# A change to a kernel

A Trainium2 kernel in Tile. Each change is traced through the code before it is run; then its result is given, and at the end why.

## The inputs

From the reference program:

~~~python
kernel_name = 'mk_xattn_seq_d2_seqx_r4_f3f353'
~~~

The reference program's inputs, by name, type and shape:

~~~text
x: float32 [8, 100, 512]
ctx_2048: float32 [8, 361, 512]
L0_xattn_w_q: float32 [512, 512]
L0_xattn_w_k: float32 [512, 512]
L0_xattn_w_v: float32 [512, 512]
L0_xattn_w_o: float32 [512, 512]
L0_xattn_alpha: float32 []
L1_xattn_ln1_scale: float32 [512]
L1_xattn_ln1_offset: float32 [512]
L1_xattn_wq1: float32 [512, 2048]
L1_xattn_bq1: float32 [2048]
L1_xattn_wk1: float32 [512, 2048]
L1_xattn_bk1: float32 [2048]
L1_xattn_wv1: float32 [512, 2048]
L1_xattn_bv1: float32 [2048]
L1_xattn_wo1: float32 [2048, 512]
L1_xattn_bo1: float32 [512]
L1_xattn_bias_k1: float32 [1, 1, 16, 128]
L1_xattn_bias_v1: float32 [1, 1, 16, 128]
L1_xattn_ln2_scale: float32 [512]
L1_xattn_ln2_offset: float32 [512]
L1_xattn_wq2: float32 [512, 2048]
L1_xattn_bq2: float32 [2048]
L1_xattn_wk2: float32 [512, 2048]
L1_xattn_bk2: float32 [2048]
L1_xattn_wv2: float32 [512, 2048]
L1_xattn_bv2: float32 [2048]
L1_xattn_wo2: float32 [2048, 512]
L1_xattn_bo2: float32 [512]
L1_xattn_bias_k2: float32 [1, 1, 16, 128]
L1_xattn_bias_v2: float32 [1, 1, 16, 128]
L1_xattn_ln_mlp_scale: float32 [512]
L1_xattn_ln_mlp_offset: float32 [512]
L1_xattn_w_fc1: float32 [512, 2048]
L1_xattn_b_fc1: float32 [2048]
L1_xattn_w_fc2: float32 [2048, 512]
L1_xattn_b_fc2: float32 [512]
~~~

## The kernel

This version passes the check below.

~~~python
import math
from contextlib import ExitStack
import concourse.bass as bass
import concourse.tile as tile
from concourse import mybir
from concourse.masks import make_identity
from concourse._compat import with_exitstack
F32 = mybir.dt.float32
AF = mybir.ActivationFunctionType
ALU = mybir.AluOpType
AX = mybir.AxisListType
PSUM = bass.MemoryType.PSUM
DRAM = bass.MemoryType.DRAM
B, L, S, D = 8, 100, 361, 512
H, K, F = 16, 128, 2048
P = 128
DT = D // P
S1 = S + 1
TS = S - 2 * P
QB = 2
NQ = QB * L
R = H * L
NG = 3
HEADS = ((0, 6), (6, 12), (12, 16))
ROWS = ((0, 576), (576, 1088), (1088, 1600))
PAIRS = ((64, 320), (576, 832), (1088, 1344))
WHOLE = ((0, 5), (5, 10), (10, 16))
LONE = 64
GWIDTH = 576
KH = 181
B11, B21, B22, T1, T2, T3, T4 = range(7)
LN_EPS = 1e-5
W_SLOTS, V_SLOTS, C_SLOTS, P_SLOTS = 6, 2, 3, 5
class Ring:
    def __init__(self, pool, shape, tag, slots, fill):
        self.pool, self.shape, self.tag, self.slots, self.fill = pool, shape, tag, slots, fill
        self.order, self.left, self.tiles, self.next = [], {}, {}, 0
    def plan(self, key):
        if key not in self.left:
            self.order.append(key)
            self.left[key] = 0
        self.left[key] += 1
    def issue(self):
        while self.next < len(self.order):
            if self.next >= self.slots and self.left[self.order[self.next - self.slots]]:
                return
            key = self.order[self.next]
            name = "_".join(map(str, key))
            self.tiles[key] = self.pool.tile(self.shape, F32, tag=self.tag, name=name)
            self.fill(key, self.tiles[key])
            self.next += 1
    def used(self, key):
        self.left[key] -= 1
        if not self.left[key]:
            del self.tiles[key]
@with_exitstack
def two_cross_attentions(ctx: ExitStack, tc: tile.TileContext, a: dict, out: bass.AP):
    nc = tc.nc
    const = ctx.enter_context(tc.tile_pool(name="const", bufs=1))
    wpool = ctx.enter_context(tc.tile_pool(name="w", bufs=W_SLOTS))
    vpool = ctx.enter_context(tc.tile_pool(name="v", bufs=V_SLOTS))
    cpool = ctx.enter_context(tc.tile_pool(name="c", bufs=C_SLOTS))
    opool = ctx.enter_context(tc.tile_pool(name="o", bufs=1))
    work = ctx.enter_context(tc.tile_pool(name="work", bufs=2))
    small = ctx.enter_context(tc.tile_pool(name="small", bufs=6))
    dram = ctx.enter_context(tc.tile_pool(name="scratch", bufs=1, space=DRAM))
    ps_s = ctx.enter_context(tc.tile_pool(name="ps_s", bufs=3, space=PSUM))
    ps_t = ctx.enter_context(tc.tile_pool(name="ps_t", bufs=2, space=PSUM))
    ps_mm = ctx.enter_context(tc.tile_pool(name="ps_mm", bufs=3, space=PSUM))
    def psum(pool, shape, name):
        return pool.tile(shape, F32, tag=pool.name, name=name)
    cTd = [dram.tile([P, 7 * 2 * KH], F32, tag=f"cTd{b}", name=f"cTd{b}") for b in range(B)]
    wkd = {}
    for l in range(2):
        for p in range(H // 2):
            wkd[l, p] = dram.tile([P, 2 * D], F32, tag=f"wkd{l}_{p}", name=f"wkd{l}_{p}")
    sbd, pbd = {}, {}
    for l in range(2):
        for b in range(B):
            sbd[l, b] = dram.tile([1, R], F32, tag=f"sbd{l}_{b}", name=f"sbd{l}_{b}")
            pbd[l, b] = dram.tile([1, R], F32, tag=f"pbd{l}_{b}", name=f"pbd{l}_{b}")
    def rows_of(ap):
        return ap.rearrange("(c p) n -> p c n", p=P)
    def fill_w(key, t):
        kind = key[0]
        if kind in ("wq", "wqe", "wkr", "wv"):
            l, p = key[1], key[-1]
            name = {"wq": "wq", "wqe": "wq", "wkr": "wk", "wv": "wv"}[kind]
            src = rows_of(a[f"L1_xattn_{name}{l + 1}"][:, p * 2 * K : (p + 1) * 2 * K])
        elif kind == "wkT":
            if key[2] == 0:
                return
            nc.sync.dma_start(out=t, in_=wkd[key[1], key[3]])
            return
        elif kind == "wo":
            l, _, c, half = key[1:]
            src = a[f"L1_xattn_wo{l + 1}"][half * 1024 : (half + 1) * 1024, c * P : (c + 1) * P]
            src = src.rearrange("(h p) n -> p h n", p=P)
        elif kind == "f1":
            src = rows_of(a["L1_xattn_w_fc1"][:, key[2] * 256 : (key[2] + 1) * 256])
        elif kind == "f2":
            c, half = key[2:]
            src = a["L1_xattn_w_fc2"][half * 1024 : (half + 1) * 1024, c * P : (c + 1) * P]
            src = src.rearrange("(h p) n -> p h n", p=P)
        else:
            return
        nc.sync.dma_start(out=t.rearrange("p (c n) -> p c n", c=src.shape[1]), in_=src)
    def fill_ctx(key, t):
        src = a["ctx_2048"][key[2]]
        nc.sync.dma_start(out=t[:, :2, :], in_=src[: 2 * P].rearrange("(c p) n -> p c n", p=P))
        nc.sync.dma_start(out=t[:TS, 2, :], in_=src[2 * P :])
    def fill_cT(key, t):
        if key[1] >= 0:
            nc.sync.dma_start(out=t.rearrange("p u c s -> p (u c s)"), in_=cTd[key[2]])
    rings = {
        "ctx": Ring(cpool, [P, 3, D], "ctx", C_SLOTS, fill_ctx),
        "cT": Ring(cpool, [P, 7, 2, KH], "cT", C_SLOTS, fill_cT),
        "w": Ring(wpool, [P, 1024], "w", W_SLOTS, fill_w),
        "v": Ring(vpool, [P, 1024], "v", V_SLOTS, fill_w),
    }
    def w4(key):
        return rings["w"].tiles[key].rearrange("p (c n) -> p c n", c=DT)
    def w8(key):
        return rings["w"].tiles[key].rearrange("p (h n) -> p h n", h=8)
    def w2(key):
        return rings["w"].tiles[key].rearrange("p (h n) -> p h n", h=2)
    units = []
    def unit(fn, *keys):
        return fn, keys
    def emit():
        for _, keys in units:
            for ring, key in keys:
                rings[ring].plan(key)
        for ring in rings.values():
            ring.issue()
        for fn, keys in units:
            fn()
            for ring, key in keys:
                rings[ring].used(key)
                rings[ring].issue()
    Z = const.tile([P, DT, QB, R], F32, tag="Z", name="Z")
    zf = Z.rearrange("p c b r -> p (c b r)")
    def carve(i):
        return zf[:, i * 2048 : (i + 1) * 2048].rearrange("p (c n) -> p c n", c=DT)
    wq0, wk0, wqk, wv0, wo0, woT = (carve(i) for i in range(6))
    qT0 = zf[:, :3200].rearrange("p (c n) -> p c n", c=DT)
    wvo = carve(2)
    q0s = zf[:, 8192 : 8192 + 1600].rearrange("p (c n) -> p c n", c=2)
    xs = [const.tile([L, D], F32, tag=f"x{b}", name=f"x{b}") for b in range(B)]
    for c in range(DT):
        rows = slice(c * P, (c + 1) * P)
        nc.sync.dma_start(out=wq0[:, c, :], in_=a["L0_xattn_w_q"][rows])
        nc.scalar.dma_start(out=wk0[:, c, :], in_=a["L0_xattn_w_k"][rows])
    for b in range(B):
        (nc.sync, nc.scalar)[b % 2].dma_start(out=xs[b], in_=a["x"][b])
    ident = const.tile([P, P], F32, tag="ident", name="ident")
    make_identity(nc, ident)
    alpha = const.tile([P, 1], F32, tag="alpha", name="alpha")
    nc.scalar.dma_start(out=alpha, in_=a["L0_xattn_alpha"].partition_broadcast(P))
    VA = ("bq1", "bk1", "bias_k1", "bv1", "bias_v1", "b_fc1")
    VC = ("bq2", "bk2", "bias_k2", "bv2", "bias_v2")
    VB = ("ln1_scale", "ln1_offset", "ln2_scale", "ln2_offset", "ln_mlp_scale", "ln_mlp_offset")
    VB += ("bo1", "bo2", "b_fc2")
    def rows_tile(names, n, i):
        t = zf[: len(names) * n, 12288 + i * P : 12288 + (i + 1) * P]
        for i, v in enumerate(names):
            v = a["L1_xattn_" + v]
            v = v.rearrange("o t h k -> (o t h) k") if len(v.shape) == 4 else v.rearrange("(h k) -> h k", k=P)
            nc.scalar.dma_start(out=t[i * n : (i + 1) * n, :], in_=v)
        return t
    rows_a = rows_tile(VA, H, 0)
    rows_c = rows_tile(VC, H, 1)
    rows_b = rows_tile(VB, DT, 2)
    vecs = const.tile([P, len(VA) + len(VC), H], F32, tag="vecs", name="vecs")
    vec_b = const.tile([P, len(VB), DT], F32, tag="vec_b", name="vec_b")
    vec = {v: vecs[:, i, :] for i, v in enumerate(VA + VC)}
    dv = const.tile([P, 2, H], F32, tag="dv", name="dv")
    dq = const.tile([P, 2, H], F32, tag="dq", name="dq")
    ones = const.tile([P, 1], F32, tag="ones", name="ones")
    nc.gpsimd.memset(ones, 1.0)
    E = const.tile([P, 2, DT, H], F32, tag="E", name="E")
    e0 = const.tile([H, 2], F32, tag="e0", name="e0")
    half = const.tile([L, 1], F32, tag="half", name="half")
    nc.gpsimd.memset(half, -0.5)
    mv = const.tile([L, B, 2], F32, tag="mv", name="mv")
    rstd = const.tile([L, B], F32, tag="rstd", name="rstd")
    ps_ = [const.tile([P, 3 * P], F32, tag=f"p{i}", name=f"p{i}") for i in range(P_SLOTS)]
    for t in ps_:
        nc.gpsimd.memset(t[:, S:], 0.0)
    def vectors():
        for names, t, n, dst in (
            (VA, rows_a, H, vecs[:, : len(VA), :]),
            (VC, rows_c, H, vecs[:, len(VA) :, :]),
            (VB, rows_b, DT, vec_b),
        ):
            m = len(names) * n
            pv = psum(ps_mm, [P, m], "pv")
            nc.tensor.transpose(pv, t, ident[:m, :m])
            nc.vector.tensor_copy(dst.rearrange("p n h -> p (n h)"), pv)
        for l in range(2):
            n = l + 1
            nc.vector.tensor_tensor(dv[:, l, :], vec[f"bias_v{n}"], vec[f"bv{n}"], ALU.subtract)
            nc.vector.tensor_tensor(dq[:, l, :], vec[f"bias_k{n}"], vec[f"bk{n}"], ALU.subtract)
            nc.vector.tensor_tensor(dq[:, l, :], dq[:, l, :], vec[f"bq{n}"], ALU.mult)
            pe = psum(ps_mm, [H, 1], f"pe{l}")
            nc.tensor.matmul(pe, dq[:, l, :], ones, start=True, stop=True)
            nc.vector.tensor_scalar(e0[:, l : l + 1], pe, 1.0 / math.sqrt(K), None, ALU.mult)
    count = [0]
    evacs = [0]
    def evacuate(dst, src):
        evacs[0] += 1
        if evacs[0] % 2:
            nc.vector.tensor_copy(dst, src)
        else:
            nc.scalar.copy(dst, src)
    def bias_score(i, rows, nsb):
        nc.gpsimd.tensor_copy(ps_[i % P_SLOTS][:rows, S:S1], nsb)
    def exps(i, sc, rows, n, nsb):
        p = ps_[i % P_SLOTS]
        nm = small.tile([P, 1], F32, tag="nm", name=f"nm_{i}")
        den = small.tile([P, 1], F32, tag="den", name=f"den_{i}")
        nc.vector.tensor_scalar(
            p[:rows, :S], sc[:rows, :S], -1.0, nsb, ALU.mult, ALU.min, accum_out=nm[:rows]
        )
        nc.scalar.activation(
            p[:rows, :n], p[:rows, :n], AF.Exp, bias=nm[:rows], scale=-1.0, accum_out=den[:rows]
        )
        return den
    def normalise(i, den, rows, n):
        p = ps_[i % P_SLOTS]
        rden = small.tile([P, 1], F32, tag="rden", name=f"rden_{i}")
        nc.vector.reciprocal(rden[:rows], den[:rows])
        nc.gpsimd.tensor_scalar(p[:rows, :n], p[:rows, :n], rden[:rows], 1.0, ALU.mult, ALU.mult)
    def transposed(i, rows, dst):
        p = ps_[i % P_SLOTS]
        pt = psum(ps_t, [P, 3, P], f"ppt_{i}")
        for k in range(3):
            nc.tensor.transpose(pt[:, k, :rows], p[:rows, k * P : (k + 1) * P], ident[:rows, :rows])
        evacuate(dst, pt[:, :, :rows])
    def ln_stats(b):
        st = small.tile([L, 6], F32, tag="stats", name=f"stats_{b}")
        nc.vector.bn_stats(st, xs[b])
        nc.vector.bn_aggr(mv[:, b, :], st)
        var = small.tile([L, 1], F32, tag="var", name=f"var_{b}")
        nc.vector.tensor_scalar(var, mv[:, b, 1:2], LN_EPS, None, ALU.add)
        nc.gpsimd.tensor_tensor(rstd[:, b : b + 1], var, half, ALU.pow)
    xT = opool.tile([P, DT, B * L], F32, tag="o", name="xT")
    def first():
        nc.scalar.dma_start(out=wv0, in_=rows_of(a["L0_xattn_w_v"]))
        nc.scalar.dma_start(out=wo0, in_=rows_of(a["L0_xattn_w_o"]))
        pqk = [psum(ps_mm if m < 3 else ps_s, [P, D], f"pqk_{m}") for m in range(DT)]
        for c in range(DT):
            for m in range(DT):
                nc.tensor.matmul(
                    pqk[m], wq0[:, c, m * P : (m + 1) * P], wk0[:, c, :], start=(c == 0), stop=(c == DT - 1)
                )
        for m in range(DT):
            nc.scalar.mul(wqk[:, m, :], pqk[m], 1.0 / math.sqrt(D))
        for c in range(DT):
            for hf in range(2):
                pt = psum(ps_t, [P, 4 * L], f"px_{c}_{hf}")
                for n in range(4):
                    nc.tensor.transpose(
                        pt[:, n * L : (n + 1) * L], xs[4 * hf + n][:, c * P : (c + 1) * P], ident[:L, :L]
                    )
                nc.vector.tensor_copy(xT[:, c, hf * 4 * L : (hf + 1) * 4 * L], pt)
        vectors()
        for m in range(DT):
            for hf in range(2):
                cols = slice(hf * 4 * L, (hf + 1) * 4 * L)
                ps = psum(ps_mm, [P, 4 * L], f"pq0_{m}_{hf}")
                for c in range(DT):
                    nc.tensor.matmul(
                        ps, wqk[:, c, m * P : (m + 1) * P], xT[:, c, cols], start=(c == 0), stop=(c == DT - 1)
                    )
                nc.vector.tensor_copy(qT0[:, m, cols], ps)
        for c in range(DT):
            ps = psum(ps_mm, [P, D], f"pwoT_{c}")
            for r in range(DT):
                nc.tensor.transpose(ps[:, r * P : (r + 1) * P], wo0[:, r, c * P : (c + 1) * P], ident)
            nc.scalar.copy(woT[:, c, :], ps)
        nc.gpsimd.tensor_tensor(q0s, qT0[:, :2, :], qT0[:, 2:, :], ALU.add)
        for m in range(DT):
            ps = psum(ps_mm, [P, D], f"pvo_{m}")
            for c in range(DT):
                nc.tensor.matmul(
                    ps, wv0[:, c, m * P : (m + 1) * P], woT[:, c, :], start=(c == 0), stop=(c == DT - 1)
                )
            nc.scalar.copy(wvo[:, m, :], ps)
    def ctx_transposed(b):
        ct, cx = rings["cT"].tiles["cT", -1, b], rings["ctx"].tiles["ctx", -1, b]
        nc.gpsimd.memset(ct[:, B22, :, KH - 1 :], 0.0)
        nc.gpsimd.memset(ct[:, T3, :, KH - 1 :], 0.0)
        for c in (2, 3, 0, 1):
            ps = psum(ps_mm, [P, S], f"pcT_{b}_{c}")
            for t in range(3):
                w = TS if t == 2 else P
                nc.tensor.transpose(ps[:, t * P : t * P + w], cx[:w, t, c * P : (c + 1) * P], ident[:w, :w])
            left, right, n = ps[:, :KH], ps[:, KH:], S - KH
            if c >= 2:
                nc.scalar.copy(ct[:, B21, c - 2, :], left)
                nc.scalar.copy(ct[:, B22, c - 2, :n], right)
            else:
                nc.scalar.copy(ct[:, B11, c, :], left)
                nc.vector.tensor_tensor(ct[:, T3, c, :n], right, ct[:, B22, c, :n], ALU.subtract)
        nc.vector.tensor_tensor(ct[:, T2], ct[:, B11], ct[:, T3], ALU.subtract)
        nc.vector.tensor_tensor(ct[:, T1], ct[:, B22], ct[:, T2], ALU.subtract)
        nc.vector.tensor_tensor(ct[:, T4], ct[:, B21], ct[:, T2], ALU.subtract)
        nc.sync.dma_start(out=cTd[b], in_=ct.rearrange("p u c s -> p (u c s)"))
    def plain_scores(sc, ct, q1, q2, q12):
        rows = q1.shape[2]
        for off, blocks in ((0, ((q1, B11), (q2, B21))), (KH, ((q1, T3), (q12, B22)))):
            n = 0
            for q, blk in blocks:
                for c in range(2):
                    nc.tensor.matmul(
                        sc[:rows, off : off + KH], q[:, c, :], ct[:, blk, c, :], start=(n == 0), stop=(n == 3)
                    )
                    n += 1
    den0 = {}
    def l0_scores(b):
        i = count[0]
        count[0] += 1
        ct = rings["cT"].tiles["cT", -1, b]
        sc = psum(ps_s, [P, 2 * KH], f"sc0_{b}")
        cols = slice(b * L, (b + 1) * L)
        plain_scores(sc, ct, qT0[:, :2, cols], qT0[:, 2:, cols], q0s[:, :, cols])
        den0[b] = i, exps(i, sc, L, S, None)
    def l0_out(b):
        i, den = den0.pop(b)
        normalise(i, den, L, S)
        cx = rings["ctx"].tiles["ctx", -1, b]
        pT = work.tile([P, 3, GWIDTH], F32, tag="pT", name=f"pT0_{b}")
        transposed(i, L, pT[:, :, :L])
        xc = work.tile([P, DT, L], F32, tag="h", name=f"xc_{b}")
        ps = psum(ps_mm, [P, DT, L], f"pxc_{b}")
        for c in range(DT):
            for t in range(3):
                w = TS if t == 2 else P
                nc.tensor.matmul(
                    ps[:, c, :], cx[:w, t, c * P : (c + 1) * P], pT[:w, t, :L], start=(t == 0), stop=(t == 2)
                )
        nc.scalar.copy(xc, ps)
        ps = psum(ps_mm, [L, D], f"pd0_{b}")
        for c in range(DT):
            nc.tensor.matmul(ps, xc[:, c, :], wvo[:, c, :], start=(c == 0), stop=(c == DT - 1))
        nc.vector.scalar_tensor_tensor(xs[b], ps, alpha[:L], xs[b], ALU.mult, ALU.add)
        ln_stats(b)
    def key0(kind, b):
        return kind, (kind, -1, b)
    def layer0_units(aside):
        res = [unit(first)]
        res.append(unit(lambda: ctx_transposed(0), key0("ctx", 0), key0("cT", 0)))
        for b in range(B):
            res.append(unit(lambda b=b: l0_scores(b), key0("cT", b)))
            if b + 1 < B:
                res.append(unit(lambda b=b: ctx_transposed(b + 1), key0("ctx", b + 1), key0("cT", b + 1)))
            res.append(unit(lambda b=b: l0_out(b), key0("ctx", b)))
            res += aside[2 * b : 2 * b + 2]
        return res
    hTs = {}
    def normed(n, q, c):
        if c == 0:
            if n < 2:
                hTs[n, q] = work.tile([P, DT, NQ], F32, tag="hT", name=f"hT_{n}_{q}", bufs=1)
            elif q % 2 == 0:
                t = cpool.tile([P, 7 * 2 * KH], F32, tag="cT", name=f"hT_{n}_{q}")
                t = t[:, : DT * 2 * NQ].rearrange("p (c n) -> p c n", c=DT)
                for i in range(2):
                    hTs[n, q + i] = t[:, :, i * NQ : (i + 1) * NQ]
                hTs["mlp", q // 2] = t
            for j in range(QB):
                b = q * QB + j
                h = work.tile([L, D], F32, tag="h", name=f"h_{n}_{b}")
                nc.vector.tensor_scalar(
                    h, xs[b], mv[:, b, 0:1], rstd[:, b : b + 1], ALU.subtract, ALU.mult
                )
                hTs["rows", j] = h
        pt = psum(ps_t, [P, NQ], f"ph_{n}_{q}_{c}")
        for j in range(QB):
            nc.tensor.transpose(
                pt[:, j * L : (j + 1) * L], hTs["rows", j][:, c * P : (c + 1) * P], ident[:L, :L]
            )
        nc.vector.tensor_scalar(
            hTs[n, q][:, c, :], pt, vec_b[:, 2 * n, c : c + 1], vec_b[:, 2 * n + 1, c : c + 1], ALU.mult, ALU.add
        )
    def bias_keys(l, p):
        w = w4(("wqe", l, p))
        tmp = w4(("tmp", l, p))
        n = l + 1
        cols = slice(p * 2 * K, (p + 1) * 2 * K)
        dk = work.tile([P, 2, 2 * K], F32, tag="h", name=f"dk_{l}_{p}")
        nc.sync.dma_start(
            out=dk[:, 0, :],
            in_=a[f"L1_xattn_bias_k{n}"].rearrange("o t h k -> (o t h k)")[cols].partition_broadcast(P),
        )
        nc.sync.dma_start(out=dk[:, 1, :], in_=a[f"L1_xattn_bk{n}"][cols].partition_broadcast(P))
        nc.gpsimd.tensor_tensor(dk[:, 0, :], dk[:, 0, :], dk[:, 1, :], ALU.subtract)
        for c in range(DT):
            nc.gpsimd.tensor_tensor(tmp[:, c, :], w[:, c, :], dk[:, 0, :], ALU.mult)
        e = small.tile([P, DT, 2], F32, tag="e", name=f"e_{l}_{p}", bufs=2)
        nc.vector.tensor_reduce(e, tmp.rearrange("p c (h k) -> p c h k", h=2), AX.X, ALU.add)
        nc.vector.tensor_scalar(E[:, l, :, 2 * p : 2 * p + 2], e, 1.0 / math.sqrt(K), None, ALU.mult)
    nsbs = {}
    def bias_scores(l, q):
        hT = hTs[l, q]
        ps = psum(ps_mm, [H, NQ], f"psb_{l}_{q}")
        for c in range(DT):
            nc.tensor.matmul(ps, E[:, l, c, :], hT[:, c, :], start=(c == 0), stop=(c == DT - 1))
        sT = work.tile([H, NQ], F32, tag="sT", name=f"sT_{l}_{q}", bufs=1)
        nc.vector.tensor_scalar(sT, ps, e0[:, l : l + 1], -1.0, ALU.add, ALU.mult)
        nsb = work.tile([P, QB, 13], F32, tag="nsb", name=f"nsb_{l}_{q}")
        for j in range(QB):
            d = sbd[l, q * QB + j]
            nc.sync.dma_start(
                out=d.rearrange("o (h t) -> (o h) t", h=H), in_=sT[:, j * L : (j + 1) * L]
            )
            d = d.rearrange("o r -> (o r)")
            with nc.allow_non_contiguous_dma(reason="one number per partition"):
                nc.sync.dma_start(out=nsb[:LONE, j, 0:1], in_=d[:LONE].rearrange("(t p) -> p t", p=LONE))
                nc.sync.dma_start(out=nsb[:, j, 1:], in_=d[LONE:].rearrange("(t p) -> p t", p=P))
        nsbs[l, q] = nsb
    def wk_transposed(l, p):
        raw, wkT = w4(("wkr", l, p)), w2(("wkT", l, 0, p))
        for j in range(2):
            pt = psum(ps_t, [P, D], f"pwk_{l}_{p}_{j}")
            for c in range(DT):
                nc.tensor.transpose(pt[:, c * P : (c + 1) * P], raw[:, c, j * K : (j + 1) * K], ident)
            evacuate(wkT[:, j, :], pt)
        nc.sync.dma_start(out=wkd[l, p], in_=rings["w"].tiles["wkT", l, 0, p])
    qs = {}
    def queries(l, q, h):
        w = w4(("wq", l, q, h // 2))
        ps = psum(ps_mm, [P, NQ], f"pq_{l}_{q}_{h}")
        for c in range(DT):
            nc.tensor.matmul(
                ps,
                w[:, c, (h % 2) * K : (h % 2 + 1) * K],
                hTs[l, q][:, c, :],
                start=(c == 0),
                stop=(c == DT - 1),
            )
        qs[h] = work.tile([P, NQ], F32, tag="q", name=f"q_{l}_{q}_{h}", bufs=3)
        nc.vector.tensor_scalar(
            qs[h], ps, vec[f"bq{l + 1}"][:, h : h + 1], 1.0 / math.sqrt(K), ALU.add, ALU.mult
        )
    def wide_queries(l, q, h):
        w = w2(("wkT", l, q, h // 2))
        for c2 in range(2):
            ps = psum(ps_mm, [P, 2, NQ], f"pqw_{l}_{q}_{h}_{c2}")
            for c in range(2):
                cc = 2 * c2 + c
                nc.tensor.matmul(
                    ps[:, c, :], w[:, h % 2, cc * P : (cc + 1) * P], qs[h], start=True, stop=True
                )
            evacuate(
                Z[:, 2 * c2 : 2 * c2 + 2, :, h * L : (h + 1) * L],
                ps.rearrange("p c (b t) -> p c b t", b=QB),
            )
    pTs, dens, sums = {}, {}, {}
    def lone_tile(l, q, j):
        i = count[0]
        count[0] += 1
        nsb = nsbs[l, q][:LONE, j, 0:1]
        bias_score(i, LONE, nsb)
        both = work.tile([P, 2, LONE], F32, tag="sums", name=f"both_{l}_{q}_{j}")
        nc.gpsimd.tensor_tensor(both, Z[:, :2, j, :LONE], Z[:, 2:, j, :LONE], ALU.add)
        sc = psum(ps_s, [P, 2 * KH], f"sc_{l}_{q}_{j}")
        plain_scores(sc, rings["cT"].tiles["cT", l, q * QB + j], Z[:, :2, j, :LONE], Z[:, 2:, j, :LONE], both)
        dens[l, q, j, 0] = i, exps(i, sc, LONE, S1, nsb), LONE
    def pair_sums(l, q, j, r):
        a1, a2 = Z[:, :, j, r : r + P], Z[:, :, j, r + P : r + 2 * P]
        t = work.tile([P, 3, 2, P], F32, tag="sums", name=f"sums_{l}_{q}_{j}_{r}")
        nc.gpsimd.tensor_tensor(t[:, 0], a2[:, :2, :], a2[:, 2:, :], ALU.add)
        nc.gpsimd.tensor_tensor(t[:, 1], t[:, 0], a1[:, :2, :], ALU.subtract)
        nc.gpsimd.tensor_tensor(t[:, 2], a1[:, 2:, :], t[:, 1], ALU.subtract)
        nc.gpsimd.tensor_tensor(a2[:, :2, :], a2[:, :2, :], a1[:, :2, :], ALU.subtract)
        sums[l, q, j, r] = {
            "A11": a1[:, :2, :], "A12": a1[:, 2:, :], "A22": a2[:, 2:, :],
            "S1": t[:, 0], "S2": t[:, 1], "S3": a2[:, :2, :], "S4": t[:, 2],
        }
    state = {}
    def product(ps, a, blk, first):
        st = state["now"]
        for c in range(2):
            nc.tensor.matmul(
                ps[:, :KH],
                st["a"][a][:, c, :],
                st["ct"][:, blk, c, :],
                start=(first and c == 0),
                stop=(c == 1),
                skip_group_check=not first,
            )
    def pair_part(l, q, j, r, part):
        key = l, q, j, r
        if part == 0:
            st = {"a": sums.pop(key), "ct": rings["cT"].tiles["cT", l, q * QB + j]}
            state[key] = st
            k = (r - LONE) // P + 1
            st["nsb"] = [nsbs[l, q][:, j, k + n : k + n + 1] for n in range(2)]
            st["i"] = [count[0], count[0] + 1]
            count[0] += 2
            st["p"] = [ps_[i % P_SLOTS] for i in st["i"]]
        st = state["now"] = state[key]
        p, n = st["p"], S - KH
        if part == 0:
            st["x"] = psum(ps_s, [P, KH], f"sx_{l}_{q}_{j}_{r}")
            product(st["x"], "A11", B11, True)
            nc.scalar.copy(p[0][:, :KH], st["x"])
            st["z"] = psum(ps_s, [P, KH], f"sz_{l}_{q}_{j}_{r}")
            product(st["z"], "S1", T1, True)
            nc.scalar.copy(p[1][:, KH:S], st["z"][:, :n])
        elif part == 1:
            product(st["x"], "S2", T2, False)
            nc.scalar.copy(p[0][:, KH:S], st["x"][:, :n])
            product(st["z"], "S4", B22, False)
            for m in range(2):
                nc.gpsimd.tensor_scalar(p[m][:, S:S1], st["nsb"][m], -1.0, 1.0, ALU.mult, ALU.mult)
            nc.vector.tensor_tensor(p[0][:, KH:S], st["z"][:, :n], p[0][:, KH:S], ALU.add)
        elif part == 2:
            product(st["x"], "S3", T3, False)
            y = psum(ps_s, [P, KH], f"sy_{l}_{q}_{j}_{r}")
            product(y, "A12", B21, True)
            nc.vector.tensor_tensor(p[1][:, KH:S], st["x"][:, :n], p[1][:, KH:S], ALU.add)
            nc.vector.tensor_tensor(p[0][:, :KH], y, p[0][:, :KH], ALU.add)
            pair_exps(key, 0)
        else:
            product(st["x"], "A22", T4, False)
            nc.scalar.copy(p[1][:, :KH], st["x"])
            pair_exps(key, 1)
    def pair_exps(key, m):
        l, q, j, r = key
        st = state[key]
        p, i = st["p"][m], st["i"][m]
        nm = small.tile([P, 1], F32, tag="nm", name=f"nm_{i}")
        den = small.tile([P, 1], F32, tag="den", name=f"den_{i}")
        nc.vector.tensor_reduce(nm, p[:, :S1], AX.X, ALU.max, negate=True)
        nc.scalar.activation(p[:, :S1], p[:, :S1], AF.Exp, bias=nm, accum_out=den)
        dens[l, q, j, r + m * P] = i, den, P
    def row_tile_normed(l, q, j, r):
        i, den, rows = dens[l, q, j, r]
        normalise(i, den, rows, S1)
    def row_tile_transposed(l, q, g, j, r):
        i, _, rows = dens.pop((l, q, j, r))
        r0, r1 = ROWS[g]
        if r == r0:
            pTs[l, q, g, j] = work.tile([P, 3, GWIDTH], F32, tag="pT", name=f"pT_{l}_{q}_{g}_{j}")
        transposed(i, rows, pTs[l, q, g, j][:, :, r - r0 : r - r0 + rows])
        if r + rows == r1:
            b = q * QB + j
            nc.sync.dma_start(out=pbd[l, b][:, r0:r1], in_=pTs[l, q, g, j][TS : TS + 1, 2, : r1 - r0])
    def mixed(l, q, g, j, c, r0, r1):
        cx = rings["ctx"].tiles["ctx", l, q * QB + j]
        ps = psum(ps_mm, [P, r1 - r0], f"pc_{l}_{q}_{g}_{j}_{c}_{r0}")
        pT = pTs[l, q, g, j][:, :, r0 - ROWS[g][0] : r1 - ROWS[g][0]]
        for k in range(3):
            w = TS if k == 2 else P
            nc.tensor.matmul(ps, cx[:w, k, c * P : (c + 1) * P], pT[:w, k, :], start=(k == 0), stop=(k == 2))
        evacuate(Z[:, c, j, r0:r1], ps)
    oTs, pbs = {}, {}
    def bias_probs(l, q, g):
        h0, h1 = WHOLE[g]
        t = work.tile([P, QB, 600], F32, tag="pb", name=f"pb_{l}_{q}_{g}", bufs=1)
        for j in range(QB):
            src = pbd[l, q * QB + j].rearrange("o r -> (o r)")[h0 * L : h1 * L]
            nc.sync.dma_start(out=t[:, j, : (h1 - h0) * L], in_=src.partition_broadcast(P))
        pbs[l, q] = t, h0
    def head_out(l, q, h):
        if (l, q) not in oTs:
            oTs[l, q] = opool.tile([P, H, NQ], F32, tag="o", name=f"oT_{l}_{q}")
        w = rings["v"].tiles["wv", l, q, h // 2].rearrange("p (c n) -> p c n", c=DT)
        t, h0 = pbs[l, q]
        add = t[:, :, (h - h0) * L : (h - h0 + 1) * L]
        nc.gpsimd.tensor_scalar(add, add, dv[:, l, h : h + 1], 1.0, ALU.mult, ALU.mult)
        ps = psum(ps_mm, [P, NQ], f"po_{l}_{q}_{h}")
        for c in range(DT):
            nc.tensor.matmul(
                ps,
                w[:, c, (h % 2) * K : (h % 2 + 1) * K],
                Z[:, c, :, h * L : (h + 1) * L],
                start=(c == 0),
                stop=(c == DT - 1),
            )
        nc.vector.scalar_tensor_tensor(
            oTs[l, q][:, h, :].rearrange("p (b t) -> p b t", b=QB),
            ps.rearrange("p (b t) -> p b t", b=QB),
            vec[f"bv{l + 1}"][:, h : h + 1],
            add,
            ALU.add,
            ALU.add,
        )
    ys = {}
    def attn_out(l, q, c):
        if c == 0:
            ys[l, q] = work.tile([P, DT, NQ], F32, tag="y", name=f"y_{l}_{q}", bufs=1)
        ps = psum(ps_mm, [P, NQ], f"pwo_{l}_{q}_{c}")
        for h in range(H):
            w = w8(("wo", l, q, c, h // 8))
            nc.tensor.matmul(ps, w[:, h % 8, :], oTs[l, q][:, h, :], start=(h == 0), stop=(h == H - 1))
        nc.scalar.activation(ys[l, q][:, c, :], ps, AF.Identity, bias=vec_b[:, 6 + l, c : c + 1])
    def back(y, off, b, then):
        ps = psum(ps_t, [L, D], f"pb_{b}")
        for c in range(DT):
            nc.tensor.transpose(ps[:, c * P : (c + 1) * P], y[:, c, off : off + L], ident)
        nc.vector.tensor_tensor(xs[b], ps, xs[b], ALU.add)
        then(b)
    gs = {}
    def hidden(hf, f):
        if f % 8 == 0:
            if f == 0:
                t = opool.tile([P, 8, 2 * NQ], F32, tag="o", name=f"g_{hf}_{f}")
            else:
                t = zf[:, (2 + hf) * 3200 : (3 + hf) * 3200].rearrange("p (f t) -> p f t", f=8)
            gs[hf, f // 8] = t
        w = w4(("f1", hf, f // 2))
        ps = psum(ps_mm, [P, 2 * NQ], f"pg_{hf}_{f}")
        for c in range(DT):
            nc.tensor.matmul(
                ps, w[:, c, (f % 2) * P : (f % 2 + 1) * P], hTs["mlp", hf][:, c, :], start=(c == 0), stop=(c == DT - 1)
            )
        nc.scalar.activation(gs[hf, f // 8][:, f % 8, :], ps, AF.Gelu, bias=vec["b_fc1"][:, f : f + 1])
    def mlp_out(hf, c):
        if c == 0:
            n = DT * 2 * NQ
            ys["mlp", hf] = zf[:, hf * n : (hf + 1) * n].rearrange("p (c t) -> p c t", c=DT)
        ps = psum(ps_mm, [P, 2 * NQ], f"pf_{hf}_{c}")
        for f in range(16):
            w = w8(("f2", hf, c, f // 8))
            nc.tensor.matmul(ps, w[:, f % 8, :], gs[hf, f // 8][:, f % 8, :], start=(f == 0), stop=(f == 15))
        nc.scalar.activation(ys["mlp", hf][:, c, :], ps, AF.Identity, bias=vec_b[:, 8, c : c + 1])
    def store(b):
        nc.sync.dma_start(out=out[b], in_=xs[b])
    W = "w"
    steps = [(l, q, g) for l in range(2) for q in range(B // QB) for g in range(NG)]
    def e_units(l):
        return [
            unit(lambda p=p: bias_keys(l, p), (W, ("wqe", l, p)), (W, ("tmp", l, p))) for p in range(H // 2)
        ]
    def project_units(n):
        l, q, g = steps[n]
        res = []
        if g == 0:
            res += [unit(lambda c=c: normed(l, q, c)) for c in range(DT)]
            res.append(unit(lambda: bias_scores(l, q)))
        later = None
        h0, h1 = HEADS[g]
        ready = next(h for h in range(H) if (h + 1) * L >= PAIRS[g][0] + 2 * P)
        for h in range(h0, h1):
            if q == 0 and (h % 2 == 0 or h == h0):
                key = "wkT", l, 0, h // 2
                if h % 2 == 0:
                    res.append(unit(lambda p=h // 2: wk_transposed(l, p), (W, ("wkr", l, h // 2)), (W, key)))
            res.append(unit(lambda h=h: queries(l, q, h), (W, ("wq", l, q, h // 2))))
            if later:
                res += later
            later = [unit(lambda h=h: wide_queries(l, q, h), (W, ("wkT", l, q, h // 2)))]
            if h == ready:
                later.append(unit(lambda: pair_sums(l, q, 0, PAIRS[g][0])))
        return res + later
    def mix_units(n, j):
        l, q, g = steps[n]
        r0, r1 = ROWS[g]
        parts = [(r0, r1)] if r1 - r0 <= 512 else [(r0, (r0 + r1) // 2), ((r0 + r1) // 2, r1)]
        return [
            unit(lambda c=c, r0=r0, r1=r1: mixed(l, q, g, j, c, r0, r1), ("ctx", ("ctx", l, q * QB + j)))
            for c in range(DT)
            for r0, r1 in parts
        ]
    def out_units(n):
        l, q, g = steps[n]
        return [unit(lambda h=h: head_out(l, q, h), ("v", ("wv", l, q, h // 2))) for h in range(*WHOLE[g])]
    def close_units(l, q):
        res = [
            unit(lambda c=c: attn_out(l, q, c), (W, ("wo", l, q, c, 0)), (W, ("wo", l, q, c, 1)))
            for c in range(DT)
        ]
        res += [unit(lambda j=j: back(ys[l, q], j * L, q * QB + j, ln_stats)) for j in range(QB)]
        return res
    def mlp_units(hf):
        norm = [unit(lambda q=q, c=c: normed(2, q, c)) for q in (2 * hf, 2 * hf + 1) for c in range(DT)]
        hid = [unit(lambda f=f: hidden(hf, f), (W, ("f1", hf, f // 2))) for f in range(F // P)]
        mlp = [
            unit(lambda c=c: mlp_out(hf, c), (W, ("f2", hf, c, 0)), (W, ("f2", hf, c, 1))) for c in range(DT)
        ]
        end = [unit(lambda j=j: back(ys["mlp", hf], j * L, hf * 4 + j, store)) for j in range(4)]
        return norm, hid, mlp, end
    def woven(x, y):
        res, k = [], 0
        for n, u in enumerate(x):
            res.append(u)
            upto = (n + 1) * len(y) // len(x)
            res += y[k:upto]
            k = upto
        return res
    def score_units(n, j):
        l, q, g = steps[n]
        key = "cT", ("cT", l, q * QB + j)
        pairs = [PAIRS[g][0], PAIRS[g][0] + 2 * P]
        res = []
        def end(r):
            return [
                unit(lambda: row_tile_normed(l, q, j, r)),
                unit(lambda: row_tile_transposed(l, q, g, j, r)),
            ]
        late = []
        if g == 0:
            res.append([unit(lambda: lone_tile(l, q, j), key)])
            late = end(0)
        for m, r in enumerate(pairs):
            after = [r + 2 * P] if m == 0 else [pairs[0]] if j == 0 else []
            for part in range(4):
                u = [unit(lambda r=r, part=part: pair_part(l, q, j, r, part), key)]
                if part == 0:
                    u = late[:1] + u
                if part == 1:
                    u += late[1:]
                    jj = j if m == 0 else j + 1
                    u += [unit(lambda x=x, jj=jj: pair_sums(l, q, jj, x)) for x in after]
                res.append(u)
            e0, e1 = end(r), end(r + P)
            res[-1] = e0[:1] + res[-1]
            res.append(e0[1:] + e1[:1])
            late = [unit(lambda: None)] + e1[1:]
        res.append(late[1:])
        return res
    units += layer0_units(e_units(0))
    units += project_units(0)
    for n, (l, q, g) in enumerate(steps):
        ahead = project_units(n + 1) if n + 1 < len(steps) else []
        half_ahead = (len(ahead) + 1) // 2
        for j in range(QB):
            fill = []
            if j == 0 and n and g == 1 and (l, q) != (0, 0):
                pl, pq, _ = steps[n - 2]
                fill += close_units(pl, pq)
            mix = mix_units(n, 0) if j else mix_units(n - 1, 1) if n else []
            part = ahead[:half_ahead] if j == 0 else ahead[half_ahead:]
            fill += woven(part, mix) if len(part) > len(mix) else woven(mix, part) if mix else part
            if j == 0 and n:
                fill.append(unit(lambda n=n: bias_probs(*steps[n - 1])))
                fill += out_units(n - 1)
            if l == 0 and q == 1:
                k = 2 * g + j
                fill += e_units(1)[4 * k // 3 : 4 * (k + 1) // 3]
            groups = score_units(n, j)
            k = 0
            for i, us in enumerate(groups):
                units += us
                upto = (i + 1) * len(fill) // len(groups)
                units += fill[k:upto]
                k = upto
    n = len(steps) - 1
    drain = mix_units(n, 1) + [unit(lambda: bias_probs(*steps[n]))] + out_units(n)
    drain += close_units(1, B // QB - 1)
    norm, hid, mlp, end = mlp_units(0)
    norm1, hid1, mlp1, end1 = mlp_units(1)
    units += woven(drain, norm)
    units += hid + woven(mlp, norm1) + woven(hid1, end) + mlp1 + end1
    emit()
_OUT = ((B, L, D), "float32")
def kernel(**inputs):
    import numpy as _np
    import concourse.bacc as _bacc
    from concourse.bass_utils import run_bass_kernel_spmd as _run
    nc = _bacc.Bacc("TRN2", target_bir_lowering=False, num_devices=1)
    arrays, args = {}, {}
    for name, value in inputs.items():
        v = _np.ascontiguousarray(value)
        arrays[f"in_{name}_dram"] = v
        args[name] = nc.dram_tensor(
            f"in_{name}_dram", v.shape, mybir.dt.from_np(v.dtype), kind="ExternalInput"
        ).ap()
    shape, dtype = _OUT
    out = nc.dram_tensor("out_0_dram", shape, mybir.dt.from_np(_np.dtype(dtype)), kind="ExternalOutput").ap()
    with tile.TileContext(nc) as tc:
        two_cross_attentions(tc, args, out)
    r = _run(nc, [arrays], core_ids=[0])
    return r.results[0]["out_0_dram"]
~~~

## The check

Each version is built for the chip and then run in the instruction-level simulator with its race detector on. The run must end, and the outputs must be finite and agree with the reference within bounds. A version can fail by a data race, a semaphore race, a deadlock, NaN or inf, wrong values, a read of memory that it has not written, or a refusal by the build. The simulator fills memory that was never written with NaN and refuses most reads of bytes that still belong to an earlier tile. Tile gives a tile its slot at its first write; tiles of one tag take their slots in the order in which the code first writes them, while other ready work may be reordered; a deadlock over slots is found when the kernel is built.

## Change 1, to the kernel above

~~~diff
--- before.py
+++ after.py
@@ -29,8 +29,9 @@
 GWIDTH = 576
 KH = 181
 B11, B21, B22, T1, T2, T3, T4 = range(7)
+A11, A12, A22, A13, A23, A33, M1, M2, M3, M4 = range(10)
 LN_EPS = 1e-5
-W_SLOTS, V_SLOTS, C_SLOTS, P_SLOTS = 6, 2, 3, 5
+W_SLOTS, V_SLOTS, C_SLOTS, P_SLOTS = 6, 2, 2, 5
 class Ring:
     def __init__(self, pool, shape, tag, slots, fill):
         self.pool, self.shape, self.tag, self.slots, self.fill = pool, shape, tag, slots, fill
@@ -64,12 +65,11 @@
     work = ctx.enter_context(tc.tile_pool(name="work", bufs=2))
     small = ctx.enter_context(tc.tile_pool(name="small", bufs=6))
     dram = ctx.enter_context(tc.tile_pool(name="scratch", bufs=1, space=DRAM))
-    ps_s = ctx.enter_context(tc.tile_pool(name="ps_s", bufs=3, space=PSUM))
-    ps_t = ctx.enter_context(tc.tile_pool(name="ps_t", bufs=2, space=PSUM))
-    ps_mm = ctx.enter_context(tc.tile_pool(name="ps_mm", bufs=3, space=PSUM))
+    ps_s = ps_t = ps_mm = ctx.enter_context(tc.tile_pool(name="ps", bufs=8, space=PSUM))
     def psum(pool, shape, name):
         return pool.tile(shape, F32, tag=pool.name, name=name)
     cTd = [dram.tile([P, 7 * 2 * KH], F32, tag=f"cTd{b}", name=f"cTd{b}") for b in range(B)]
+    cxd = [dram.tile([P, 10 * P], F32, tag=f"cxd{b}", name=f"cxd{b}") for b in range(B)]
     wkd = {}
     for l in range(2):
         for p in range(H // 2):
@@ -105,15 +105,32 @@
         else:
             return
         nc.sync.dma_start(out=t.rearrange("p (c n) -> p c n", c=src.shape[1]), in_=src)
-    def fill_ctx(key, t):
+    def fill_ctx0(key, t):
         src = a["ctx_2048"][key[2]]
+        t = t[:, : 3 * D].rearrange("p (k n) -> p k n", k=3)
         nc.sync.dma_start(out=t[:, :2, :], in_=src[: 2 * P].rearrange("(c p) n -> p c n", p=P))
         nc.sync.dma_start(out=t[:TS, 2, :], in_=src[2 * P :])
+    def fill_ctx(key, t):
+        if key[1] < 0:
+            return fill_ctx0(key, t)
+        src = a["ctx_2048"][key[2]]
+        t = t.rearrange("p (m u n) -> p m u n", m=2, n=P)
+        nc.sync.dma_start(out=t[:, :, A11, :], in_=src[:P].rearrange("p (m n) -> p m n", m=2)[:, :, :P])
+        nc.sync.dma_start(
+            out=t[:, :, A12:A13, :], in_=src[P : 2 * P].rearrange("p (m u n) -> p m u n", m=2, n=P)
+        )
+        nc.sync.dma_start(
+            out=t[:TS, :, A13:A33, :], in_=src[2 * P :].rearrange("p (m u n) -> p m u n", m=2, n=P)
+        )
+        d = cxd[key[2]].rearrange("p (m u n) -> p m u n", m=2, n=P)
+        nc.sync.dma_start(out=t[:, :, M1:, :], in_=d[:, :, 1:, :])
+        nc.sync.dma_start(out=t[:TS, :, A33, :], in_=d[:TS, :, 0, :])
     def fill_cT(key, t):
         if key[1] >= 0:
             nc.sync.dma_start(out=t.rearrange("p u c s -> p (u c s)"), in_=cTd[key[2]])
     rings = {
-        "ctx": Ring(cpool, [P, 3, D], "ctx", C_SLOTS, fill_ctx),
+        "ctx": Ring(cpool, [P, 20 * P], "ctx", C_SLOTS, fill_ctx),
+        "ctx0": Ring(work, [P, 9 * GWIDTH // 2], "pT", 2, fill_ctx0),
         "cT": Ring(cpool, [P, 7, 2, KH], "cT", C_SLOTS, fill_cT),
         "w": Ring(wpool, [P, 1024], "w", W_SLOTS, fill_w),
         "v": Ring(vpool, [P, 1024], "v", V_SLOTS, fill_w),
@@ -287,8 +304,22 @@
                     ps, wv0[:, c, m * P : (m + 1) * P], woT[:, c, :], start=(c == 0), stop=(c == DT - 1)
                 )
             nc.scalar.copy(wvo[:, m, :], ps)
+    def ctx0(b):
+        t = rings["ctx0" if b % 2 else "ctx"].tiles["ctx", -1, b]
+        return t[:, : 3 * D].rearrange("p (k n) -> p k n", k=3)
+    def ctx_sums(b):
+        cx = ctx0(b).rearrange("p k (m u n) -> p k m u n", m=2, n=P)
+        t = work.tile([P, 2, 5, P], F32, tag="pb", name=f"msum_{b}", bufs=1)
+        nc.gpsimd.tensor_tensor(t[:, :, 1], cx[:, 0, :, 1], cx[:, 1, :, 1], ALU.add)
+        nc.gpsimd.tensor_tensor(t[:, :, 2], t[:, :, 1], cx[:, 0, :, 0], ALU.subtract)
+        nc.gpsimd.tensor_tensor(t[:, :, 3], cx[:, 0, :, 1], cx[:, 0, :, 0], ALU.subtract)
+        nc.gpsimd.tensor_tensor(t[:, :, 4], cx[:, 1, :, 0], t[:, :, 2], ALU.subtract)
+        nc.gpsimd.tensor_tensor(t[:TS, :, 0], cx[:TS, 2, :, 0], cx[:TS, 2, :, 1], ALU.subtract)
+        out = cxd[b].rearrange("p (m u n) -> p m u n", m=2, n=P)
+        nc.sync.dma_start(out=out[:, :, 1:, :], in_=t[:, :, 1:, :])
+        nc.sync.dma_start(out=out[:TS, :, 0, :], in_=t[:TS, :, 0, :])
     def ctx_transposed(b):
-        ct, cx = rings["cT"].tiles["cT", -1, b], rings["ctx"].tiles["ctx", -1, b]
+        ct, cx = rings["cT"].tiles["cT", -1, b], ctx0(b)
         nc.gpsimd.memset(ct[:, B22, :, KH - 1 :], 0.0)
         nc.gpsimd.memset(ct[:, T3, :, KH - 1 :], 0.0)
         for c in (2, 3, 0, 1):
@@ -328,9 +359,12 @@
         den0[b] = i, exps(i, sc, L, S, None)
     def l0_out(b):
         i, den = den0.pop(b)
-        normalise(i, den, L, S)
-        cx = rings["ctx"].tiles["ctx", -1, b]
-        pT = work.tile([P, 3, GWIDTH], F32, tag="pT", name=f"pT0_{b}")
+        rden = small.tile([P, 1], F32, tag="rden", name=f"rden_{i}")
+        nc.vector.reciprocal(rden[:L], den[:L])
+        p = ps_[i % P_SLOTS]
+        nc.vector.tensor_scalar(p[:L, :S], p[:L, :S], rden[:L], None, ALU.mult)
+        cx = ctx0(b)
+        pT = work.tile([P, 3, P], F32, tag="sums", name=f"pT0_{b}")
         transposed(i, L, pT[:, :, :L])
         xc = work.tile([P, DT, L], F32, tag="h", name=f"xc_{b}")
         ps = psum(ps_mm, [P, DT, L], f"pxc_{b}")
@@ -347,7 +381,7 @@
         nc.vector.scalar_tensor_tensor(xs[b], ps, alpha[:L], xs[b], ALU.mult, ALU.add)
         ln_stats(b)
     def key0(kind, b):
-        return kind, (kind, -1, b)
+        return "ctx0" if kind == "ctx" and b % 2 else kind, (kind, -1, b)
     def layer0_units(aside):
         res = [unit(first)]
         res.append(unit(lambda: ctx_transposed(0), key0("ctx", 0), key0("cT", 0)))
@@ -356,6 +390,7 @@
             if b + 1 < B:
                 res.append(unit(lambda b=b: ctx_transposed(b + 1), key0("ctx", b + 1), key0("cT", b + 1)))
             res.append(unit(lambda b=b: l0_out(b), key0("ctx", b)))
+            res.append(unit(lambda b=b: ctx_sums(b), key0("ctx", b)))
             res += aside[2 * b : 2 * b + 2]
         return res
     hTs = {}
@@ -544,19 +579,58 @@
         i, _, rows = dens.pop((l, q, j, r))
         r0, r1 = ROWS[g]
         if r == r0:
-            pTs[l, q, g, j] = work.tile([P, 3, GWIDTH], F32, tag="pT", name=f"pT_{l}_{q}_{g}_{j}")
-        transposed(i, rows, pTs[l, q, g, j][:, :, r - r0 : r - r0 + rows])
+            t = work.tile([P, 9 * GWIDTH // 2], F32, tag="pT", name=f"pT_{l}_{q}_{g}_{j}")
+            pTs[l, q, g, j] = t[:, : 9 * (r1 - r0) // 2].rearrange("p (u n) -> p u n", u=9)
+        t = pTs[l, q, g, j]
+        t3 = t[:, :6, :].rearrange("p (k h) n -> p k (h n)", k=3)
+        transposed(i, rows, t3[:, :, r - r0 : r - r0 + rows])
         if r + rows == r1:
             b = q * QB + j
-            nc.sync.dma_start(out=pbd[l, b][:, r0:r1], in_=pTs[l, q, g, j][TS : TS + 1, 2, : r1 - r0])
-    def mixed(l, q, g, j, c, r0, r1):
-        cx = rings["ctx"].tiles["ctx", l, q * QB + j]
-        ps = psum(ps_mm, [P, r1 - r0], f"pc_{l}_{q}_{g}_{j}_{c}_{r0}")
-        pT = pTs[l, q, g, j][:, :, r0 - ROWS[g][0] : r1 - ROWS[g][0]]
-        for k in range(3):
-            w = TS if k == 2 else P
-            nc.tensor.matmul(ps, cx[:w, k, c * P : (c + 1) * P], pT[:w, k, :], start=(k == 0), stop=(k == 2))
-        evacuate(Z[:, c, j, r0:r1], ps)
+            nc.sync.dma_start(out=pbd[l, b][:, r0:r1], in_=t3[TS : TS + 1, 2, :])
+            nc.gpsimd.tensor_tensor(t[:, 6], t[:, 1], t[:, 0], ALU.subtract)
+            nc.gpsimd.tensor_tensor(t[:, 1], t[:, 1], t[:, 3], ALU.subtract)
+            nc.gpsimd.tensor_tensor(t[:, 7], t[:, 3], t[:, 6], ALU.subtract)
+            nc.gpsimd.tensor_tensor(t[:, 8], t[:, 2], t[:, 7], ALU.subtract)
+    mixes = {}
+    def mixed(l, q, g, j, m, part):
+        cx = rings["ctx"].tiles["ctx", l, q * QB + j].rearrange("p (m u n) -> p m u n", m=2, n=P)[:, m]
+        pT = pTs[l, q, g, j]
+        r0, r1 = ROWS[g]
+        h = (r1 - r0) // 2
+        c11, c12 = Z[:, 2 * m, j, r0 : r0 + h], Z[:, 2 * m, j, r0 + h : r1]
+        c21, c22 = Z[:, 2 * m + 1, j, r0 : r0 + h], Z[:, 2 * m + 1, j, r0 + h : r1]
+        def add(ps, blk, u, first=False, more=True, last=True, w=P):
+            nc.tensor.matmul(
+                ps, cx[:w, blk, :], pT[:w, u, :], start=first, stop=last, skip_group_check=more
+            )
+        name = f"{l}_{q}_{g}_{j}_{m}"
+        if part == 0:
+            x, z = psum(ps_mm, [P, h], f"mx_{name}"), psum(ps_mm, [P, h], f"mz_{name}")
+            mixes[m] = x, z
+            add(x, A11, 0, True, False)
+            nc.scalar.copy(c11, x)
+            add(z, M1, 6, True, False, False)
+            add(z, A23, 5, more=False, w=TS)
+            nc.scalar.copy(c22, z)
+            return
+        x, z = mixes[m]
+        if part == 1:
+            add(x, M2, 7)
+            nc.scalar.copy(c12, x)
+            add(z, M4, 3, last=False)
+            add(z, A33, 5, w=TS)
+            nc.vector.tensor_tensor(c12, z, c12, ALU.add)
+        elif part == 2:
+            add(x, M3, 1)
+            y = psum(ps_mm, [P, h], f"my_{name}")
+            add(y, A12, 2, True, False, False)
+            add(y, A13, 4, more=False, w=TS)
+            nc.vector.tensor_tensor(c22, x, c22, ALU.add)
+            nc.vector.tensor_tensor(c11, y, c11, ALU.add)
+        else:
+            add(x, A22, 8, last=False)
+            add(x, A23, 4, w=TS)
+            nc.scalar.copy(c21, x)
     oTs, pbs = {}, {}
     def bias_probs(l, q, g):
         h0, h1 = WHOLE[g]
@@ -659,12 +733,10 @@
         return res + later
     def mix_units(n, j):
         l, q, g = steps[n]
-        r0, r1 = ROWS[g]
-        parts = [(r0, r1)] if r1 - r0 <= 512 else [(r0, (r0 + r1) // 2), ((r0 + r1) // 2, r1)]
         return [
-            unit(lambda c=c, r0=r0, r1=r1: mixed(l, q, g, j, c, r0, r1), ("ctx", ("ctx", l, q * QB + j)))
-            for c in range(DT)
-            for r0, r1 in parts
+            unit(lambda m=m, part=part: mixed(l, q, g, j, m, part), ("ctx", ("ctx", l, q * QB + j)))
+            for m in range(2)
+            for part in range(4)
         ]
     def out_units(n):
         l, q, g = steps[n]
~~~

### Trace

1. Hunks in order.
 - Constants: block indices A11..M4 = 0..9; `C_SLOTS` 3 to 2 (rings "ctx" and "cT").
 - Pools: `ps_s`, `ps_t`, `ps_mm` become one pool "ps", 8 buffers, one tag; new DRAM tiles `cxd[b]` [128,1280].
 - Fills: `fill_ctx0` holds the old layout; `fill_ctx` loads ten blocks per half, five of them from `cxd`; ring "ctx" widens to 2560; new ring "ctx0" takes tag "pT" of `work`.
 - Layer 0: `ctx0(b)`, `ctx_sums(b)` (tag "pb"), `l0_out` normalises on VectorE and uses tag "sums", `key0` routes odd b, one extra unit per b.
 - `row_tile_transposed`: a 9-block pT with four GpSimd differences.
 - `mixed`: four parts per half m, PSUM tiles x and z held across parts; `mix_units` gives 8 units.

2. SBUF space, bytes per partition. const: Z 51200, xs 16384, `ps_` 7680, the rest about 2400, so about 77.6 K. w 24576, v 8192. c: 2*10240 + 2*10136 = 40752. o 12800. work: pT 2*10368 = 20736, h 4096, hT 3200, sT 800, nsb 256, q 2400, sums 6144, pb 5120, y 3200 = 45952. small about 1 K. The total is about 210.9 K against about 208 KiB (about 212,800 bytes). The old c was 48840 and the old work about 38720, so the sum even falls by about 0.9 K. It fits. PSUM: 8 tiles of at most 2 KiB, eight banks.

3. Ring "ctx" with 2 slots. Order: (-1,0),(-1,2),(-1,4),(-1,6),(0,0),(0,1),... Key (-1,4) needs (-1,0) finished; its last use is `ctx_sums(0)`, well before `ctx_transposed(4)`. Key (0,0) is issued after `ctx_sums(4)`, and (0,1) after `ctx_sums(6)`. In the steps, b=2q is mixed at j=1 of g=0,1,2 and b=2q+1 one half-step later, ending at j=0 of the next q's g=0. Key 2q+2 needs 2q, finished at g=2 j=1; its first use is g=0 j=1 of the next q. Key 2q+3 needs 2q+1, finished at g=0 j=0; its first use is g=1 j=0. No KeyError and no cycle.

4. Is `cxd` written before it is read? `fill_ctx` for (0,0) comes after `ctx_sums(0)`, for (0,1) after `ctx_sums(1)`, and (0,2) much later. `cxd` is a Tile DRAM tile, so the read is ordered behind the writing DMAs. Layer 1 reads the same data. Closed.

5. Ring "cT" with 2 slots. Layer 0: `ctx_transposed(b+1)` follows `l0_scores(b)`, and key b+1 needs b-1, which `l0_scores(b-1)` ended. In the steps the two keys 2q and 2q+1 live through all g; 2q ends at g=2 j=0, before 2q+2 is first read. The MLP's `normed(2, ...)` takes two tiles of this tag, hf=0 and hf=1, after every score is done. Two slots suffice.

6. Tag "pT". Ring "ctx0" issues b=1 and 3 at the start; b=5 waits for `ctx_sums(1)`, b=7 for `ctx_sums(3)`. All end in layer 0, before the first `pT_0_0_0_0`. Then pT(n,0) is used by the mix at j=1 while pT(n,1) is filled, and pT(n+1,0) comes after mix(n,0) ended: two live. Widths: 2592 ≥ 1536. Closed.
 Tags "sums" and "pb": pT0 is 1536 bytes inside 3072 and is gone before `pair_sums`; msum is the 5120 bytes counted above, released by its two DMAs.

7. Unwritten bytes. msum block 0 is written only on `[:TS]`, and only `[:TS]` is stored and loaded (`t[:TS, :, A33, :]`, `d[:TS, :, 0, :]`). A13 and A23 are loaded on 105 partitions. Reads in `mixed`: A23 with u=5, A33 with u=5, A13 with u=4 and A23 with u=4 all pass `w=TS`. A11, A12, A22 and M1..M4 are loaded on all 128. pT blocks 0..5 are all filled: 64+4*128 = 576 for g=0 and 4*128 = 512 otherwise. Blocks 6..8 come from blocks 0..3.
 Does the last row tile really arrive last? `score_units` puts the lone tile in part 1 of pair one, the second tile of pair one in part 1 of pair two, and `late[1:]` at the end is the tile ending at r1. Yes, so the differences see complete blocks.

8. Slices. `fill_ctx` gives A11 = rows 0..127, column block 0 of half m; A12 and A22 (1:3) = rows 128..255, column blocks 0 and 1; A13 and A23 (3:5) = rows 256..360. With A21 = rows 0..127, column block 1: M1 = A21+A22, M2 = M1-A11, M3 = A21-A11, M4 = A12-M2, A33 = A13-A23. pT: u0..u5 = B11,B12,B21,B22,B31,B32; then u6 = B12-B11, u1 = B12-B22, u7 = B22-u6, u8 = B21-u7. The read of u1 for u6 precedes its overwrite. The `pbd` DMA reads only k=2, untouched.

9. Algebra.
 - x: A11·B11, copied to c11. z: M1·u6 + A23·B32, copied to c22.
 - Part 1: x += M2·u7, copied to c12; z += M4·B22 + (A13-A23)·B32, so z holds M1·u6 + M4·B22 + A13·B32. c12 is Winograd's C12 with the third block.
 - Part 2: x += M3·u1, which is (A11-A21)(B22-B12). c22 = x + M1·u6 + A23·B32, correct. c11 += A12·B21 + A13·B31, correct.
 - Part 3: x += A22·u8 + A23·B31, which is C21.
 Z index 2m for block 0 and 2m+1 for block 1 matches columns m*256+u*128. The row halves, 288 or 256, match (k h). Every value is right in exact arithmetic, and fp32 rounding grows only mildly.

10. PSUM flags. The Trainium skill's PSUM page says a `first_mm` clears a whole bank's bits, and a later matmul without it adds where bits are set. x, z and y each own a bank, output 128 partitions, same columns. The first matmul has start=True; later ones add. The read after stop and the following add are separate accesses to the same tile, ordered by Tile. The bank collision rule holds by that serialisation. The reopened groups carry skip_group_check, including the last=False ones. Vector adds take one PSUM input. GpSimd touches only SBUF.

11. Deadlock over 8 slots? At worst in code order: pair x and z (2), mix x and z (2), one y or a transient, and a second transient: about 6. `first` holds four pqk. Slots come from a free pool, so a long-held mx does not block the tile eight later. `mixes[m]` is keyed by m alone, yet m=0's four parts all precede m=1's, and one mix ends within its own fill.

12. Z hazards. Eight mix units replace four, within the same half-step. At g=2 the ahead heads 0..5 (rows 0..599) and the mixes (rows 576..1087 on j=1, then 1088..1599 on j=0) meet only near rows 576..599 of head 5; head 5's query is in the second half, after `out_units` of g=1. Unharmed.
 `l0_out`: VectorE scales p in place by rden[:L], and column S onwards stays zero. Fine.

13. Weighing. No fault was found. The riskiest access is the reopened x and z accumulation over the merged PSUM tag; it closes by one bank per tile, start=True on the first matmul only, and at most about six live tiles of eight. The residual risk is slot behaviour under the merged tag. The forecast is a pass.

Verdict before the run: it passes the check (chance of passing: 82 in 100).

### Result

The version passed the check.

## Why change 1 passed

A near version produced NaN or inf:

~~~text
NonfiniteError: cxd0_89 has 5888 nan elements, 3.5937499999999996%
~~~

From that version to this one:

~~~diff
--- before.py
+++ after.py
@@ -123,5 +123,7 @@
             out=t[:TS, :, A13:A33, :], in_=src[2 * P :].rearrange("p (m u n) -> p m u n", m=2, n=P)
         )
-        nc.sync.dma_start(out=t[:, :, A33:, :], in_=cxd[key[2]].rearrange("p (m u n) -> p m u n", m=2, n=P))
+        d = cxd[key[2]].rearrange("p (m u n) -> p m u n", m=2, n=P)
+        nc.sync.dma_start(out=t[:, :, M1:, :], in_=d[:, :, 1:, :])
+        nc.sync.dma_start(out=t[:TS, :, A33, :], in_=d[:TS, :, 0, :])
     def fill_cT(key, t):
         if key[1] >= 0:
@@ -598,7 +600,7 @@
         c11, c12 = Z[:, 2 * m, j, r0 : r0 + h], Z[:, 2 * m, j, r0 + h : r1]
         c21, c22 = Z[:, 2 * m + 1, j, r0 : r0 + h], Z[:, 2 * m + 1, j, r0 + h : r1]
-        def add(ps, blk, u, first=False, last=True, w=P):
+        def add(ps, blk, u, first=False, more=True, last=True, w=P):
             nc.tensor.matmul(
-                ps, cx[:w, blk, :], pT[:w, u, :], start=first, stop=last, skip_group_check=not first
+                ps, cx[:w, blk, :], pT[:w, u, :], start=first, stop=last, skip_group_check=more
             )
         name = f"{l}_{q}_{g}_{j}_{m}"
@@ -606,8 +608,8 @@
             x, z = psum(ps_mm, [P, h], f"mx_{name}"), psum(ps_mm, [P, h], f"mz_{name}")
             mixes[m] = x, z
-            add(x, A11, 0, True)
+            add(x, A11, 0, True, False)
             nc.scalar.copy(c11, x)
-            add(z, M1, 6, True, False)
-            add(z, A23, 5, w=TS)
+            add(z, M1, 6, True, False, False)
+            add(z, A23, 5, more=False, w=TS)
             nc.scalar.copy(c22, z)
             return
@@ -616,5 +618,5 @@
             add(x, M2, 7)
             nc.scalar.copy(c12, x)
-            add(z, M4, 3, False, False)
+            add(z, M4, 3, last=False)
             add(z, A33, 5, w=TS)
             nc.vector.tensor_tensor(c12, z, c12, ALU.add)
@@ -622,10 +624,10 @@
             add(x, M3, 1)
             y = psum(ps_mm, [P, h], f"my_{name}")
-            add(y, A12, 2, True, False)
-            add(y, A13, 4, w=TS)
+            add(y, A12, 2, True, False, False)
+            add(y, A13, 4, more=False, w=TS)
             nc.vector.tensor_tensor(c22, x, c22, ALU.add)
             nc.vector.tensor_tensor(c11, y, c11, ALU.add)
         else:
-            add(x, A22, 8, False, False)
+            add(x, A22, 8, last=False)
             add(x, A23, 4, w=TS)
             nc.scalar.copy(c21, x)
~~~

The weakest place is the scratch round trip. `ctx_sums` writes block 0 of `msum` (A13 - A23) only on `t[:TS, :, 0]`, with TS = 361 - 256 = 105, and stores it with `out[:TS, :, 0, :]`. So in every `cxd[b]`, partitions 105 to 127 of block 0 are never written.

The near version loaded all five blocks on all partitions: `in_=cxd[key[2]].rearrange(...)`. That reads 23 partitions x 2 halves x 128 columns = 5888 unwritten elements of 128 x 1280 = 163840, which is 3.59375 %: exactly the count and share in the message for `cxd0_89`.

The passing version splits the load. `d[:, :, 1:, :]` takes M1 to M4, stored on all 128 partitions, and `d[:TS, :, 0, :]` takes only the 105 stored ones. Downstream, `add(z, A33, 5, w=TS)` stops at the same partition, so the SBUF tail is never read either.

The rule behind the printed message is the check's: memory never written holds NaN. The message shows it applied to a DMA's DRAM source. The near version's matmul was already limited by `w=TS`, so those NaN had no printed path to the output; its effect on a chip is not run.

The trace in hindsight. The forecast was right. Step 7 covers the printed failure: block 0 is "written only on `[:TS]`, and only `[:TS]` is stored and loaded", which is the point where the near version failed; step 4 adds the write before read.

Step 12 is false in "Eight mix units replace four": for g=0 the old code split 576 rows (above 512) into two parts, giving 4 x 2 = 8 units, so the count changes only for g=1 and g=2.

The SBUF sums, Winograd products and ring orders recount correctly. Step 11 rests on an estimate, "about 6", and on slot behaviour outside the printed code; the pass settles that the build finds no deadlock under the merged tag, and that the space fits.

To carry over. When a change parks partly filled blocks in DRAM scratch, compare the partition range of each block's store with that of its reload, not only with the range that the matmul finally uses.
